# A change to a kernel

A Trainium2 kernel in raw Bass. Each change is traced through the code before it is run; then its result is given, and at the end why.

## The inputs

From the reference program:

~~~python
kernel_name = 'mk_xattn_ffn_d1_seqx_r2_69ca5d'
~~~

The reference program's inputs, by name, type and shape:

~~~text
x: float32 [1, 4096, 512]
ctx_768: float32 [1, 3202, 384]
mask_BxS_bf1: bool [1, 4096]
mask_BxS2_bf1: bool [1, 3202]
L0_xattn_Wq: float32 [512, 128]
L0_xattn_Wk: float32 [384, 128]
L0_xattn_Wv: float32 [384, 512]
L0_xattn_W_film_in: float32 [512, 1024]
L0_xattn_b_film_in: float32 [1024]
L0_xattn_W_film_out: float32 [512, 1024]
L0_xattn_b_film_out: float32 [1024]
L0_xattn_g_norm_in: float32 [512]
L0_xattn_b_norm_in: float32 [512]
L0_xattn_g_norm_out: float32 [512]
L0_xattn_b_norm_out: float32 [512]
L0_xattn_g_ffn: float32 [512]
L0_xattn_b_ffn: float32 [512]
L0_xattn_W1: float32 [512, 2048]
L0_xattn_b1: float32 [2048]
L0_xattn_W2: float32 [2048, 512]
L0_xattn_b2: float32 [512]
L0_xattn_log_dt: float32 [512]
L0_xattn_A_re: float32 [512, 64]
L0_xattn_A_im: float32 [512, 64]
L0_xattn_C_re: float32 [512, 64]
L0_xattn_C_im: float32 [512, 64]
L0_xattn_D_skip: float32 [512]
L0_xattn_mod_gate: float32 []
L0_ffn_w1: float32 [2048, 512]
L0_ffn_conv_w: float32 [2048, 1, 3]
L0_ffn_conv_b: float32 [2048]
L0_ffn_w2: float32 [512, 2048]
~~~

## The kernel

This version passes the check below. Parts that the changes do not touch are left out, as marked.

~~~python
import math
from contextlib import ExitStack
import numpy as np
import concourse.bass as bass
from concourse import mybir
F32 = mybir.dt.float32
BF16 = mybir.dt.bfloat16
F32R = mybir.dt.float32r
I32 = mybir.dt.int32
U8 = mybir.dt.uint8
ALU = mybir.AluOpType
ACT = mybir.ActivationFunctionType
AX = mybir.AxisListType
P = 128
T, D = 4096, 512
G, DV = 3202, 384
H, DH = 4, 32
# ... lines 18 to 21 left out
TILES = T // P
# ... lines 23 to 28 left out
SCALE = 1.0 / math.sqrt(DH)
SEGS = 22
SEG = -(-G // SEGS)
CAND = SEGS * 8
# ... lines 33 to 35 left out
BANK = 512
SCORE_CHUNKS = -(-G // BANK)
# ... lines 38 to 40 left out
    def sb(name, shape, dt=F32):
        return scope.enter_context(nc.sbuf_tensor(name, shape, dt))
# ... lines 43 to 45 left out
I8 = mybir.dt.int8
# ... lines 47 to 53 left out
def prepare(nc, sem, const, a, KT, mean, dram):
    scope, sb, ps = phase_scope(nc)
# ... lines 56 to 65 left out
    with scope:
# ... lines 67 to 115 left out
        with nc.Block() as block:
# ... lines 117 to 193 left out
            def _(pool):
# ... lines 195 to 199 left out
                def load_piece(m, k):
                    into = next_w[:, k] if m == 0 else next_w[:, k].rearrange("p (e d) -> p e d", e=4)
                    pool.dma_start(into, w1_p[k, :, :] if m == 0 else w2_p[k, :, :, :]).then_inc(s[f"next_in{k}"], 16)
# ... lines 203 to 415 left out
            def _(act):
                def std(q):
                    act.wait_ge(s["std_wanted"], q + 1)
                    nc.scalar.activation(rstd[:], mv[:, :, 1], ACT.Sqrt, bias=eps[:, 0:1]).then_inc(s["std_ready"], 1)
# ... lines 420 to 424 left out
                def high_keys(q):
                    n = key_count(q)
                    act.wait_ge(s["k_done"], q + 1)
                    for h in range(H):
# ... lines 429 to 431 left out
                def copy_turned(q):
                    if q:
                        act.wait_ge(s["q_done"], q)
                    for c in range(DC):
                        act.wait_ge(s["x_turned"], DC * q + c + 1)
                        nc.scalar.activation(xtT[:, c, :], tp[:, c, :], ACT.Copy).then_inc(s["xtT_ready"], 1)
                def copy_product(q):
                    if q in FILMS:
                        if q:
                            act.wait_ge(s["film_stored"], 16 * (q // 2))
                        for c in range(VC):
                            u = bank_use(q, c)
                            act.wait_ge(s["mp_done"], u + 1)
                            nc.scalar.activation(film[:, c, :], mp[u % 2][:], ACT.Copy, scale=gate[:, 0:1]).then_inc(s["mp_read"], 1)
# ... lines 446 to 451 left out
                def sizes_of(m):
                    for k in range(PIECES):
                        act.wait_ge(s[f"next_in{k}"], 16 * (m + 1))
                        act.drain()
                        nc.scalar.activation(junk[:], next_w[:, k], ACT.Abs, accum_out=sizes[:, m, k:k + 1]).then_inc(s["sized"], 1)
# ... lines 457 to 460 left out
                def scale(m):
                    act.wait_ge(s["inverse_ready"], m + 1)
                    for k in range(PIECES):
                        nc.scalar.activation(next_w[:, k], next_w[:, k], ACT.Identity, scale=inverse[:, m:m + 1], bias=plus_round[:, 0:1]).then_inc(s["scaled"], 1)
                def finish(m):
                    for k in range(PIECES):
# ... lines 467 to 470 left out
                        nc.scalar.activation(rounded[:, i % 2], next_w[:, k], ACT.Identity, bias=minus_round[:, 0:1]).then_inc(s["rounded"], 1)
# ... lines 472 to 487 left out
                copy_turned(0)
                base(1)
                copy_turned(1)
# ... lines 491 to 493 left out
                copy_turned(2)
                copy_total(0)
                copy_product(2)
                scale(0)
                base(3)
                copy_turned(3)
# ... lines 500 to 502 left out
                copy_turned(4)
# ... lines 504 to 506 left out
                copy_turned(5)
# ... lines 508 to 510 left out
                scale(1)
                base(6)
                copy_turned(6)
# ... lines 514 to 517 left out
                copy_turned(7)
# ... lines 519 to 521 left out
            def _(pe):
# ... lines 523 to 549 left out
                def product(q):
                    pe.wait_ge(s[f"ring_in{q % 2}"], 16 * (q // 2 + 1))
                    if q in FILMS:
                        for c in range(VC):
                            into = bank(bank_use(q, c))
                            for k in range(DC):
                                last = nc.tensor.matmul(into[:], lhsT=wvT[:, k, c * P:(c + 1) * P], rhs=ring[:, q % 2, k, :],
                                                        start=(k == 0), stop=(k == DC - 1))
                            last.then_inc(s["mp_done"], 1)
                    else:
                        into = bank(bank_use(q))
                        for k in range(DC):
                            last = nc.tensor.matmul(into[0:1, :], lhsT=offset[:, k:k + 1], rhs=ring[:, q % 2, k, :], start=(k == 0), stop=(k == DC - 1))
                        last.then_inc(s["mp_done"], 1)
                def total_size(m):
                    pe.wait_ge(s["sized"], PIECES * (m + 1))
                    into = bank(total_use(m))
                    for k in range(PIECES):
                        last = nc.tensor.matmul(into[:, 0:1], lhsT=every[:], rhs=sizes[:, m, k:k + 1], start=(k == 0), stop=(k == PIECES - 1))
# ... lines 569 to 581 left out
                    turn_x(q)
                    if q in TOTALS:
                        total_size(TOTALS.index(q))
                    product(q)
                    queries(q)
def attention(nc, sem, const, a, KT, dram):
    scope, sb, ps = phase_scope(nc)
    ident, ones = const["ident"], const["ones"]
    with scope:
        ctx = sb("ctx", [P, GC, DV])
        hidden = sb("hidden", [P, G], I8)
        S = sb("S", [P, 2, H, G])
# ... lines 594 to 600 stand in the diff
        count = sb("count", [P, H])
        expected = sb("expected", [P, H])
        zeros = sb("zeros", [P, H])
        sign_of_zero = sb("sign_of_zero", [P, H])
        flags = sb("flags", [1, H + 1])
        masked = sb("masked", [1, 1], I32)
        mrow = sb("mrow", [1, 1])
        tmask8 = sb("tmask8", [P, TILES], U8)
        tmask = sb("tmask", [P, TILES])
        nmax = sb("nmax", [P, H])
        etop = sb("etop", [P, H, TOP], BF16)
        den = sb("den", [P, H])
        lden = sb("lden", [P, H])
        ebias = sb("ebias", [P, 2, H])
        u = sb("u", [P, DV])
        score = [ps(f"score{k}", [P, 2, BANK]) for k in range(2)]
        tp = [ps(f"turn{k}", [P, 4, P]) for k in range(2)]
        up = ps("up", [P, BANK])
        fp = ps("fp", [P, BANK])
        mask8 = E[:, 0, :].bitcast(U8)[:, 0:G]
        signs = E[:, 0, :].bitcast(BF16)[:, 0:G]
        s = {n: sem("attn_" + n) for n in (
            "ctx_in", "mask_in", "tmask_ready", "zeros_set", "zero_signed", "expected_set", "q_in0", "q_in1", "score_done", "score_copied", "below_ready", "counted",
            "flags_done", "flags_copied", "tops_final", "lden_ready", "ebias_ready", "e_ready", "e_used", "summed01", "summed02", "summed", "last_summed", "turned",
            "turn_copied", "times_done", "u_copied", "u_stored", "passed")}
        PAIRS_OF_HEADS = (slice(1, 3), slice(0, 4, 3))
        EARLY, LATE = (1, 2), (3, 0)
        GROUPS = 2 * SCORE_CHUNKS
        TURNS = SCORE_CHUNKS
        UNROLL = 4
        FIRST = 3
        STEADY = TILES - 4
        def live(n):
            return not isinstance(n, int) or 0 <= n < TILES
        def chunk(j):
            return slice(j * BANK, min((j + 1) * BANK, G))
        def pair_of(h):
            return 0 if h in EARLY else 1
        def bank(p, j):
            return (p * SCORE_CHUNKS + j) % 2
        with nc.Block() as block:
            @block.sync
            def _(sp):
# ... lines 644 to 653 left out
                sp.wait_ge(s["mask_in"], 32)
                sp.dma_start(ctx[:, 0:GC - 1, :], a["ctx"][0:(GC - 1) * P, :].rearrange("(k p) c -> p k c", p=P)).then_inc(s["ctx_in"], 16)
                sp.dma_start(ctx[0:GLAST, GC - 1, :], a["ctx"][(GC - 1) * P:G, :]).then_inc(s["ctx_in"], 16)
                with sp.Fori(0, TILES // 2 - 1) as i:
                    for b in range(2):
                        sp.wait_ge(s["score_done"], GROUPS * (2 * i + b + 1))
                        load_queries(2 * i + b + 2, b)
            @block.gpsimd
            def _(pool):
                nc.gpsimd.memset(zeros[:], 0.0).then_inc(s["zeros_set"], 1)
                nc.gpsimd.memset(expected[:], float(G - 2 * TOP + 1))
                pool.drain()
# ... lines 666 to 673 stand in the diff
                                                ALU.add).then_inc(s["summed01"], 1)
                    if last:
                        return
                    pool.drain()
                    pool.wait_ge(s["e_used"], H * n + 6)
                    for j in range(SCORE_CHUNKS):
                        nc.gpsimd.tensor_tensor(S[:, b, 0, chunk(j)], S[:, b, 0, chunk(j)], S[:, b, 2, chunk(j)],
                                                ALU.add).then_inc(s["summed02"], 1)
                    pool.drain()
                    for j in range(SCORE_CHUNKS):
                        nc.gpsimd.tensor_tensor(S[:, b, 0, chunk(j)], S[:, b, 0, chunk(j)], S[:, b, 3, chunk(j)],
                                                ALU.add).then_inc(s["summed"], 1)
                with pool.Fori(0, TILES // 2 - 1) as i:
                    for b in range(2):
                        turn(2 * i + b, b)
                turn(TILES - 2, 0)
                turn(TILES - 1, 1, last=True)
            @block.vector
            def _(dve):
# ... lines 693 to 702 left out
                def segments(n, b, h):
                    dve.wait_ge(s["score_copied"], GROUPS * n + SCORE_CHUNKS * (pair_of(h) + 1) + 2)
                    dve.sem_inc(s["passed"], 1)
                    with dve.If(any_masked > 0):
                        nc.vector.scalar_tensor_tensor(S[:, b, h, :], hidden[:], MASKED, S[:, b, h, :], ALU.mult, ALU.add)
                        dve.drain()
                    for k in range(SEGS):
                        nc.vector.max(cand[:, h, 8 * k:8 * k + 8], S[:, b, h, k * SEG:min((k + 1) * SEG, G)])
                def keep_top(n, b, h):
                    dve.wait_ge(s["e_ready"], H * n + h + 1)
                    nc.vector.scalar_tensor_tensor(S[:, b, h, :], S[:, b, h, :], tops[:, b, h, TOP - 1:TOP], E[:, h % 2, :],
                                                   ALU.is_ge, ALU.mult).then_inc(s["e_used"], 1)
                def exact(b, h):
                    src, rest = S[:, b, h, :], E[:, 0, :]
# ... lines 717 to 723 left out
                    nc.vector.tensor_tensor(rest, rest, S[:, b, h, :], ALU.is_equal)
                    dve.drain()
                    nc.vector.scalar_tensor_tensor(S[:, b, h, :], rest, LOWEST, S[:, b, h, :], ALU.mult, ALU.add)
                    dve.drain()
                def thresholds(b, heads):
                    dve.drain()
                    for r in range(TOP // 8):
                        for h in heads:
                            nc.vector.max(tops[:, b, h, 8 * r:8 * r + 8], cand[:, h, :])
                        dve.drain()
                        if r < TOP // 8 - 1:
                            for h in heads:
                                nc.vector.match_replace(cand[:, h, :], tops[:, b, h, 8 * r:8 * r + 8], cand[:, h, :], LOWEST)
                            dve.drain()
                    for h in heads:
                        nc.vector.tensor_scalar(tied[:, h:h + 1], tops[:, b, h, TOP - 2:TOP - 1], tops[:, b, h, TOP - 1:TOP], 2.0 ** -100, ALU.subtract, ALU.is_lt)
                    dve.drain()
                    for h in heads:
                        last = nc.vector.tensor_scalar(below[:, h:h + 1], tied[:, h:h + 1], BEYOND, tops[:, b, h, TOP - 1:TOP], ALU.mult, ALU.subtract)
                    last.then_inc(s["below_ready"], 1)
                def check(n, b):
                    dve.wait_ge(s["flags_copied"], n + 1)
                    dve.sem_inc(s["passed"], 1)
                    some = dve.value_load(flags[0:1, H:H + 1].bitcast(I32), min_val=0, max_val=2 ** 31 - 1)
                    with dve.If(some > 0):
                        for h in range(H):
                            this = dve.value_load(flags[0:1, h:h + 1].bitcast(I32), min_val=0, max_val=2 ** 31 - 1)
                            with dve.If(this > 0):
                                exact(b, h)
                    dve.sem_inc(s["tops_final"], 1)
                def turn(n, b, first=False):
                    segments(n, b, 1)
                    segments(n, b, 2)
                    if not first:
                        check(n - 1, 1 - b)
                    thresholds(b, EARLY)
                    if not first:
                        keep_top(n - 1, 1 - b, 0)
                        keep_top(n - 1, 1 - b, 1)
                        keep_top(n - 1, 1 - b, 2)
                        keep_top(n - 1, 1 - b, 3)
                    segments(n, b, 3)
                    segments(n, b, 0)
                    thresholds(b, LATE)
                dve.sem_inc(s["e_used"], 2)
                turn(0, 0, first=True)
                for n in range(1, FIRST):
                    turn(n, n % 2)
# ... lines 772 to 778 stand in the diff
                dve.drain()
                for j in range(SCORE_CHUNKS):
                    nc.vector.tensor_tensor(S[:, 1, 2, chunk(j)], S[:, 1, 2, chunk(j)], S[:, 1, 3, chunk(j)], ALU.add)
                dve.drain()
                dve.wait_ge(s["summed01"], SCORE_CHUNKS * TILES)
                for j in range(SCORE_CHUNKS):
                    nc.vector.tensor_tensor(S[:, 1, 0, chunk(j)], S[:, 1, 0, chunk(j)], S[:, 1, 2, chunk(j)], ALU.add).then_inc(s["last_summed"], 1)
            @block.scalar
            def _(act):
                act.sem_inc(s["score_copied"], 2)
                act.sem_inc(s["turn_copied"], 2)
                act.sem_inc(s["u_stored"], 16)
                act.sem_inc(s["u_copied"], 1)
                def copy_scores(n, b, p, j):
                    act.wait_ge(s["score_done"], GROUPS * n + SCORE_CHUNKS * p + j + 1)
                    w = chunk(j).stop - chunk(j).start
                    nc.scalar.activation(S[:, b, PAIRS_OF_HEADS[p], chunk(j)], score[bank(p, j)][:, :, 0:w], ACT.Copy).then_inc(s["score_copied"], 1)
                def count_kept(n, b, h):
                    act.drain()
                    act.wait_ge(s["e_used"], H * n + 1)
# ... lines 799 to 804 stand in the diff
                def sums_of_exps(n, b):
                    act.wait_ge(s["tops_final"], n + 1)
                    nc.scalar.mul(nmax[:], tops[:, b, :, 0], -SCALE)
                    act.drain()
                    for h in range(H):
                        nc.scalar.activation(etop[:, h, :], tops[:, b, h, :], ACT.Exp, bias=nmax[:, h:h + 1], scale=SCALE,
                                             accum_out=den[:, h:h + 1])
                    act.drain()
                    nc.scalar.activation(lden[:], den[:], ACT.Ln, scale=float(H)).then_inc(s["lden_ready"], 1)
                def probabilities(n, b, h):
                    if h == 0:
                        act.wait_ge(s["ebias_ready"], n + 1)
                    act.wait_ge(s["e_used"], H * n + h + 1)
                    nc.scalar.activation(E[:, h % 2, :], S[:, b, h, :], ACT.Exp, bias=ebias[:, b, h:h + 1],
                                         scale=SCALE).then_inc(s["e_ready"], 1)
                def copy_turned(n, b, g):
                    act.wait_ge(s["turned"], TURNS * n + g + 1)
                    act.wait_ge(s["times_done"], TURNS * n + g + 1)
                    w = min(4, GC - 4 * g)
                    e = (TURNS * b + g) % 2
                    if g < TURNS - 1:
                        nc.scalar.activation(attnT[:, e], tp[e][:], ACT.Copy).then_inc(s["turn_copied"], 1)
                    else:
                        nc.scalar.activation(attnT[:, e, 0:w - 1, :], tp[e][:, 0:w - 1, :], ACT.Copy)
                        nc.scalar.activation(attnT[0:GLAST, e, w - 1, :], tp[e][0:GLAST, w - 1, :], ACT.Copy).then_inc(s["turn_copied"], 1)
                def copy_context(n):
                    act.wait_ge(s["times_done"], TURNS * (n + 1) + 2)
                    act.sem_inc(s["passed"], 1)
                    act.wait_ge(s["u_stored"], 16 * (n + 1))
                    act.sem_inc(s["passed"], 1)
                    nc.scalar.activation(u[:], up[:, 0:DV], ACT.Copy, scale=tmask[:, bass.ds(n, 1)]).then_inc(s["u_copied"], 1)
                    act.wait_ge(s["u_copied"], n + 2)
                    act.sem_inc(s["passed"], 1)
                    act.dma_start(dram["u"][bass.ts(n, P), :], u[:]).then_inc(s["u_stored"], 16)
                act.wait_ge(s["zeros_set"], 1)
                nc.scalar.activation(sign_of_zero[:], zeros[:], ACT.Sign, bias=zeros[:, 0:1]).then_inc(s["zero_signed"], 1)
                nc.scalar.preload_act_table_set("natural_log_exp_and_others")
                def turn(n, b):
                    if live(n - 1):
                        count_kept(n - 1, 1 - b, 0)
                    if live(n - 3):
                        copy_context(n - 3)
                    if live(n - 2):
                        copy_turned(n - 2, b, 0)
                    if live(n - 1):
                        copy_flags(n - 1)
                    if live(n):
                        copy_scores(n, b, 1, 0)
                    if live(n - 2):
                        copy_turned(n - 2, b, 1)
                    if live(n - 1):
                        sums_of_exps(n - 1, 1 - b)
                        probabilities(n - 1, 1 - b, 0)
                        probabilities(n - 1, 1 - b, 1)
                    if live(n - 2):
                        copy_turned(n - 2, b, 2)
                    if live(n):
                        copy_scores(n, b, 1, 1)
                    if live(n - 1):
                        probabilities(n - 1, 1 - b, 2)
                    if live(n - 2):
                        copy_turned(n - 2, b, 3)
                    if live(n - 1):
                        probabilities(n - 1, 1 - b, 3)
                    if live(n):
                        copy_scores(n, b, 1, 2)
                        copy_scores(n, b, 1, 3)
                    if live(n - 2):
                        copy_turned(n - 2, b, 4)
                    if live(n):
                        copy_scores(n, b, 1, 4)
                        copy_scores(n, b, 1, 5)
                        copy_scores(n, b, 1, 6)
                        count_kept(n, b, 1)
                        count_kept(n, b, 2)
                    if live(n - 2):
                        copy_turned(n - 2, b, 5)
                    if live(n + 1):
                        copy_scores(n + 1, 1 - b, 0, 0)
                        copy_scores(n + 1, 1 - b, 0, 1)
                        copy_scores(n + 1, 1 - b, 0, 2)
                        copy_scores(n + 1, 1 - b, 0, 3)
                        copy_scores(n + 1, 1 - b, 0, 4)
                        copy_scores(n + 1, 1 - b, 0, 5)
                        copy_scores(n + 1, 1 - b, 0, 6)
                    if live(n - 2):
                        copy_turned(n - 2, b, 6)
                    if live(n):
                        count_kept(n, b, 3)
                for n in range(-1, FIRST):
                    turn(n, n % 2)
                act.wait_ge(s["tmask_ready"], 1)
# ... lines 897 to 903 stand in the diff
            def _(pe):
                pe.sem_inc(s["times_done"], 2)
                def scores(n, b, p, j):
                    if p == 0 and j == 0:
                        pe.wait_ge(s[f"q_in{b}"], 16 * 4 * ((n - b) // 2 + 1) if isinstance(n, int) else 16 * 2 * (n - b) + 16 * 4)
                    if not isinstance(n, int) or n >= 2:
                        if p == 0:
                            pe.wait_ge(s["summed01"], SCORE_CHUNKS * (n - 2) + j + 1)
                            pe.wait_ge(s["summed02"], SCORE_CHUNKS * (n - 2) + j + 1)
                        else:
                            pe.wait_ge(s["summed"], SCORE_CHUNKS * (n - 2) + j + 1)
                    pe.wait_ge(s["score_copied"], GROUPS * n + SCORE_CHUNKS * p + j + 1)
                    w = chunk(j).stop - chunk(j).start
                    for part in range(2):
                        for e, h in enumerate((1, 2) if p == 0 else (0, 3)):
                            at = slice(h % 2 * 2 * DH, (h % 2 + 1) * 2 * DH)
                            last = nc.tensor.matmul(score[bank(p, j)][:, e, 0:w], lhsT=q[at, b, part, h // 2, :],
                                                    rhs=KT[at, h // 2, chunk(j)], start=(part == 0), stop=(part == 1))
                    last.then_inc(s["score_done"], 1)
                def flags(n):
                    pe.wait_ge(s["counted"], H * (n + 1))
                    if not live(n - 1):
                        pe.wait_ge(s["expected_set"], 1)
                    nc.tensor.matmul(fp[0:1, 0:H], lhsT=ones[:, 0:1], rhs=expected[:], start=True, stop=False)
                    nc.tensor.matmul(fp[0:1, 0:H], lhsT=ones[:, 0:1], rhs=count[:], start=False, stop=True).then_inc(s["flags_done"], 1)
                def turn_attention(n, b, g):
                    if isinstance(n, int) and n == TILES - 1:
                        pe.wait_ge(s["last_summed"], g + 1)
                    else:
                        pe.wait_ge(s["summed"], TURNS * n + g + 1)
                    pe.wait_ge(s["turn_copied"], TURNS * n + g + 1)
                    e = (TURNS * b + g) % 2
                    for c in range(4 * g, min(4 * g + 4, GC)):
                        w = P if c < GC - 1 else GLAST
                        last = nc.tensor.transpose(tp[e][0:w, c - 4 * g, :], S[:, b, 0, c * P:c * P + w], ident[:])
                    last.then_inc(s["turned"], 1)
                def times_context(n, b, g):
                    pe.wait_ge(s["turn_copied"], TURNS * n + g + 3)
                    if g == 0:
                        pe.wait_ge(s["u_copied"], n + 1)
                    e = (TURNS * b + g) % 2
                    for c in range(4 * g, min(4 * g + 4, GC)):
                        w = P if c < GC - 1 else GLAST
                        last = nc.tensor.matmul(up[:, 0:DV], lhsT=attnT[0:w, e, c - 4 * g, :], rhs=ctx[0:w, c, :],
                                                start=(c == 0), stop=(c == GC - 1))
                    last.then_inc(s["times_done"], 1)
                def turn(n, b):
                    if live(n):
                        scores(n, b, 1, 0)
                    if live(n - 1):
                        flags(n - 1)
                    if live(n - 2):
                        times_context(n - 2, b, 0)
                        turn_attention(n - 2, b, 2)
                    if live(n):
                        scores(n, b, 1, 1)
                    if live(n - 2):
                        turn_attention(n - 2, b, 3)
                    if live(n):
                        scores(n, b, 1, 2)
                    if live(n - 2):
                        times_context(n - 2, b, 1)
                    if live(n):
                        scores(n, b, 1, 3)
                    if live(n - 2):
                        turn_attention(n - 2, b, 4)
                        times_context(n - 2, b, 2)
                        turn_attention(n - 2, b, 5)
                    if live(n):
                        scores(n, b, 1, 4)
                        scores(n, b, 1, 5)
                    if live(n - 2):
                        turn_attention(n - 2, b, 6)
                    if live(n):
                        scores(n, b, 1, 6)
                    if live(n - 2):
                        times_context(n - 2, b, 3)
                        times_context(n - 2, b, 4)
                    if live(n + 1):
                        scores(n + 1, 1 - b, 0, 0)
                        scores(n + 1, 1 - b, 0, 1)
                        scores(n + 1, 1 - b, 0, 2)
                        scores(n + 1, 1 - b, 0, 3)
                        scores(n + 1, 1 - b, 0, 4)
                        scores(n + 1, 1 - b, 0, 5)
                        scores(n + 1, 1 - b, 0, 6)
                    if live(n - 2):
                        times_context(n - 2, b, 5)
                        times_context(n - 2, b, 6)
                    if live(n - 1):
                        turn_attention(n - 1, 1 - b, 0)
                        turn_attention(n - 1, 1 - b, 1)
                for n in range(-1, FIRST):
                    if n == 2:
                        pe.wait_ge(s["ctx_in"], 32)
                    turn(n, n % 2)
# ... lines 1000 to 1007 stand in the diff
    PIECE = 16
    with scope:
        u = sb("mod_u", [P, 2, DV])
        xt = sb("mod_xt", [P, 2, D])
        uT = sb("mod_uT", [P, 2, 2, VC, P], F32R)
        wf = sb("mod_wf", [P, VC, 2 * D])
        wf_parts = sb("mod_wf_parts", [P, 2, VC, 2 * D], F32R)
        wg = sb("mod_wg", [P, VC, D])
        wb = sb("mod_wb", [P, VC, D])
        gain = sb("mod_gain", [P, D])
        offset = sb("mod_offset", [P, D])
        fbg = sb("mod_fbg", [P, 2 * D])
# ... lines 1020 to 1034 left out
        x_by_channel = X[:].rearrange("p c d -> p (c d)").rearrange("p (d c) -> p d c", c=TILES)
# ... lines 1036 to 1038 left out
        with nc.Block() as block:
            @block.sync
            def _(sp):
# ... lines 1042 to 1051 left out
                for n in range(2, TILES):
# ... lines 1053 to 1100 left out
            def _(dve):
# ... lines 1102 to 1140 left out
                with dve.Fori(0, TILES // 2 - 1) as i:
# ... lines 1142 to 1145 left out
                low_u(TILES // 2 - 1, 1)
                stats_of(TILES // 2 - 1, 1)
                film(TILES // 2 - 1, 0)
                film(TILES // 2 - 1, 1)
                dve.drain()
            @block.scalar
            def _(act):
# ... lines 1153 to 1155 left out
                def root(m, b):
                    act.wait_ge(s["std_wanted"], 2 * m + b + 1)
                    nc.scalar.activation(rstd[:, b:b + 1], mv[:, b, 1:2], ACT.Sqrt, bias=eps2[:, 0:1], scale=1.0 + EPS).then_inc(s["std_ready"], 1)
# ... lines 1159 to 1170 left out
                with act.Fori(0, TILES // 2 - 1) as i:
# ... lines 1172 to 1174 left out
                high_u(TILES // 2 - 1, 1)
                root(TILES // 2 - 1, 1)
                act.wait_ge(s["tables_in"], 32)
            @block.tensor
            def _(pe):
# ... lines 1180 to 1203 left out
                with pe.Fori(0, TILES // 2 - 1) as i:
# ... lines 1205 to 1217 left out
CHUNKS = TILES
# ... lines 1219 to 1221 left out
def s4d(nc, sem, const, a, W, root, powers, first_tables, X, dram):
    scope, sb, ps = phase_scope(nc)
# ... lines 1224 to 1233 left out
    BLOCK = POWERS
    BLOCKS = CHUNKS // BLOCK
    BOTH = 2 * GP
    with scope:
        Q = first_tables + [sb(f"s4_Q{k}", [P, 2, GP, P + 1]) for k in range(2, RING)]
        S = sb("s4_S", [P, 2, 2, CHUNKS + 1, BOTH])
# ... lines 1240 to 1242 left out
        turn = sb("s4_turn", [P, BLOCK, 2, 2, BOTH])
# ... lines 1244 to 1269 left out
        with nc.Block() as block:
# ... lines 1271 to 1306 left out
            def _(pool):
# ... lines 1308 to 1323 left out
                def chunk_turn(G):
                    if G:
                        pool.wait_ge(s["S_ready"], 2 * G)
# ... lines 1327 to 1340 left out
            def _(dve):
# ... lines 1342 to 1372 left out
                def carry(first, halves):
                    G = first // 2
# ... lines 1375 to 1386 left out
                    dve.wait_ge(s["turn_ready"], G + 1)
# ... lines 1388 to 1434 left out
            def _(act):
# ... lines 1436 to 1439 left out
                def copy_states(g, k):
                    act.wait_ge(s["U_turned"], UG * g + k + 1)
                    first = GP * (g % 2) + UP * k
                    for part in range(2):
                        last = nc.scalar.activation(S[:, g // 2 % 2, part, 1:CHUNKS + 1, first:first + UP].rearrange("p c (q k) -> p q k c", k=SIDE),
                                                    stp[:, :, part].rearrange("p q (k c) -> p q k c", k=SIDE), ACT.Copy,
                                                    scale=-1.0 if part else 1.0)
                    last.then_inc(s["U_copied"], 1)
                def gather(g):
# ... lines 1449 to 1462 left out
                    nc.scalar.activation(Krow[:, P - 1:P], ksp[:, 0:1], ACT.Identity, bias=skip[:, g:g + 1]).then_inc(s["K_row"], 1)
# ... lines 1464 to 1591 left out
def feed_forward(nc, sem, const, a, mean, dram, both, passed_on):
    scope, sb, ps = phase_scope(nc)
# ... lines 1594 to 1598 left out
    with scope:
# ... lines 1600 to 1650 left out
        with nc.Block() as block:
# ... lines 1652 to 1759 left out
            def _(pool):
# ... lines 1761 to 1774 left out
                def bias(g):
# ... lines 1776 to 1804 left out
            def _(dve):
# ... lines 1806 to 1913 left out
                def turn(g):
# ... lines 1915 to 2034 left out
            def _(act):
# ... lines 2036 to 2044 left out
                def root(name, ready, g):
                    act.wait_ge(s[name + "_wanted"], QUAD + g if name == "sum" else g + 1)
                    nc.scalar.activation(rstd[name][:], mv[name][:, :, 1], ACT.Sqrt, bias=const["eps"][:, 0:1]).then_inc(s[ready], 1)
# ... lines 2048 to 2078 left out
                def turn(g):
                    for f in range(FC):
                        F = FC * g + f
                        if g == 0:
                            if f + 2 < FC:
                                high1(f + 2)
                            high2(f)
                        if F >= RING:
                            act.wait_ge(s["second_done"], F - RING + 1)
                        if F >= 2:
                            act.wait_ge(s["low_ready"], F - 1)
                        act.wait_ge(s["hidden"], F + 1)
                        nc.scalar.activation(whole[:, F % 2], fp[f % 2][:], ACT.Gelu, bias=b1[:, f:f + 1])
                        nc.scalar.activation(gelu[:, 0, F % RING], fp[f % 2][:], ACT.Gelu, bias=b1[:, f:f + 1]).then_inc(s["gelu_done"], 1)
                        if g + 1 < QUADS and f in TURN_U:
                            copy_u(g + 1, TURN_U.index(f))
                        if g and f in TURN_Q:
                            copy_q(g - 1, TURN_Q.index(f))
                        if g == 0 and f == FC - 1:
                            store_edges()
                        if g and f == 1:
                            root("out", "out_ready", g - 1)
                        if g and f == 6:
                            root("x", "x_root", g - 1)
                        if g + 1 < QUADS and f == 14:
                            root("sum", "sum_ready", g + 1)
                    if g + 1 < QUADS:
                        for k in range(QUAD):
                            copy_h(g + 1, k)
# ... lines 2108 to 2112 left out
                def first_root(k):
                    act.wait_ge(s["sum_wanted"], k + 1)
                    nc.scalar.activation(rstd["sum"][:, k:k + 1], mv["sum"][:, k, 1:2], ACT.Sqrt, bias=const["eps"][:, 0:1]).then_inc(s["sum_ready"], 1)
# ... lines 2116 to 2144 left out
            def _(pe):
# ... lines 2146 to 2219 left out
                def turn(g):
                    for f in range(FC):
                        F = FC * g + f
                        first(F)
                        if f >= 2:
                            second(F - 2)
                        if g + 1 < QUADS:
                            if f in TURN_U:
                                turn_u(g + 1, TURN_U.index(f))
                            if f in FILM:
                                film(g + 1, FILM.index(f))
                        if g and f in TURN_Q:
                            turn_q(g - 1, TURN_Q.index(f))
                    if g + 1 < QUADS:
                        turn_h(g + 1, 0)
                        turn_h(g + 1, 1)
                    second(FC * g + FC - 2)
                    if g + 1 < QUADS:
                        turn_h(g + 1, 2)
                        turn_h(g + 1, 3)
                    second(FC * g + FC - 1)
# ... lines 2241 to 2289 left out
def bit_feed_forward(nc, sem, const, a, mean, dram, out, both, passed_on):
    scope, sb, ps = phase_scope(nc)
    FC = HID // P
    JC = FC // 2
    STEP = BIT_STEP
# ... lines 2295 to 2302 left out
    with scope:
# ... lines 2304 to 2323 left out
        scale = sb("bf_scale", [P, 2, STEP])
# ... lines 2325 to 2347 left out
        with nc.Block() as block:
# ... lines 2349 to 2532 left out
            def _(act):
# ... lines 2534 to 2540 left out
                def first_tap(i):
# ... lines 2542 to 2546 left out
                    for e in range(2):
                        f = 2 * j + e
                        last = nc.scalar.activation(conv[:, j % DEEP, e, 0:w], hp[i % 2][:, e, 0:w], ACT.Identity, bias=tap_bias[:, f:f + 1],
                                                    scale=taps[:, f, 0:1])
# ... lines 2551 to 2563 left out
                def copy_scale(n):
# ... lines 2565 to 2567 left out
                    nc.scalar.activation(scale[:, n % 2, 0:QUAD * rows(n)], step_rows[:, 0:QUAD * rows(n)], ACT.Copy).then_inc(s["scale_ready"], 1)
                def round_up(n, j):
                    act.wait_ge(s["scaled"], JC * n + j + 1)
                    nc.scalar.activation(part(n, j), part(n, j), ACT.Identity, bias=rounding[:, 0:1]).then_inc(s["raised_up"], 1)
                def round_down(n, j):
# ... lines 2573 to 2577 left out
                    nc.scalar.activation(gq[:, n % 2, 2 * j:2 * j + 2, 0:QUAD * rows(n)], part(n, j), ACT.Identity,
                                         bias=rounding[:, 1:2]).then_inc(s["rounded"], 1)
# ... lines 2580 to 2688 left out
        def sb(name, shape, dt=F32):
            return whole.enter_context(nc.sbuf_tensor(name, shape, dt))
# ... lines 2691 to 2790 left out
~~~

## The check

Each version is built for the chip and then run in the instruction-level simulator with its race detector on. The run must end, and the outputs must be finite and agree with the reference within bounds. A version can fail by a data race, a semaphore race, a deadlock, NaN or inf, wrong values, a read of memory that it has not written, or a refusal by the build. The simulator fills memory that was never written with NaN and refuses most reads of bytes that still belong to an earlier tile.

## Change 1, to the kernel above

~~~diff
--- before.py
+++ after.py
@@ -594,7 +594,9 @@
         E = sb("E", [P, 2, G])
         attnT = sb("attnT", [P, 2, 4, P])
         q = sb("q", [P, 2, 2, H // 2, P], F32R)
-        cand = sb("cand", [P, H, CAND])
+        candidates = sb("cand", [P, -(-G // 4)])
+        cand = candidates[:, 0:H * CAND].rearrange("p (h k) -> p h k", h=H)
+        last_signs = candidates[:].bitcast(I8)[:, 0:G]
         tops = sb("tops", [P, 2, H, TOP])
         tied = sb("tied", [P, H])
         below = sb("below", [P, H])
@@ -666,8 +668,9 @@
                 pool.wait_ge(s["zero_signed"], 1)
                 nc.gpsimd.tensor_tensor(expected[:], expected[:], sign_of_zero[:], ALU.subtract).then_inc(s["expected_set"], 1)
                 def turn(n, b, last=False):
-                    pool.wait_ge(s["lden_ready"], n + 1)
-                    nc.gpsimd.tensor_tensor(ebias[:, b, :], nmax[:], lden[:], ALU.subtract).then_inc(s["ebias_ready"], 1)
+                    if not last:
+                        pool.wait_ge(s["lden_ready"], n + 1)
+                        nc.gpsimd.tensor_tensor(ebias[:, b, :], nmax[:], lden[:], ALU.subtract).then_inc(s["ebias_ready"], 1)
                     pool.wait_ge(s["e_used"], H * n + 4)
                     for j in range(SCORE_CHUNKS):
                         nc.gpsimd.tensor_tensor(S[:, b, 0, chunk(j)], S[:, b, 0, chunk(j)], S[:, b, 1, chunk(j)],
@@ -772,7 +775,17 @@
                 with dve.Fori(0, STEADY // UNROLL) as i:
                     for j in range(UNROLL):
                         turn(UNROLL * i + FIRST + j, (FIRST + j) % 2)
-                turn(TILES - 1, 1)
+                segments(TILES - 1, 1, 1)
+                segments(TILES - 1, 1, 2)
+                check(TILES - 2, 0)
+                thresholds(1, EARLY)
+                keep_top(TILES - 2, 0, 0)
+                keep_top(TILES - 2, 0, 1)
+                segments(TILES - 1, 1, 3)
+                segments(TILES - 1, 1, 0)
+                thresholds(1, LATE)
+                keep_top(TILES - 2, 0, 2)
+                keep_top(TILES - 2, 0, 3)
                 check(TILES - 1, 1)
                 for h in range(H):
                     keep_top(TILES - 1, 1, h)
@@ -799,6 +812,20 @@
                     act.wait_ge(s["below_ready"], 2 * n + (1 if h in EARLY else 2))
                     nc.scalar.activation(signs, S[:, b, h, :], ACT.Sign, bias=below[:, h:h + 1],
                                          accum_out=count[:, h:h + 1]).then_inc(s["counted"], 1)
+                def count_last(h, into):
+                    act.drain()
+                    if h in EARLY:
+                        act.wait_ge(s["e_used"], H * (TILES - 2) + 3)
+                        act.wait_ge(s["below_ready"], 2 * TILES - 1)
+                    else:
+                        act.wait_ge(s["below_ready"], 2 * TILES)
+                    nc.scalar.activation(into, S[:, 1, h, :], ACT.Sign, bias=below[:, h:h + 1],
+                                         accum_out=count[:, h:h + 1]).then_inc(s["counted"], 1)
+                def last_bias():
+                    act.drain()
+                    for h in range(H):
+                        last = nc.scalar.activation(ebias[:, 1, h:h + 1], lden[:, h:h + 1], ACT.Identity, bias=nmax[:, h:h + 1], scale=-1.0)
+                    last.then_inc(s["ebias_ready"], 1)
                 def copy_flags(n):
                     act.wait_ge(s["flags_done"], n + 1)
                     nc.scalar.activation(flags[0:1, 0:H], fp[0:1, 0:H], ACT.Copy, accum_out=flags[0:1, H:H + 1]).then_inc(s["flags_copied"], 1)
@@ -897,7 +924,47 @@
                 with act.Fori(0, STEADY // UNROLL) as i:
                     for j in range(UNROLL):
                         turn(UNROLL * i + FIRST + j, (FIRST + j) % 2)
-                for n in range(TILES - 1, TILES + 3):
+                n = TILES - 1
+                count_kept(n - 1, 0, 0)
+                copy_context(n - 3)
+                copy_turned(n - 2, 1, 0)
+                copy_flags(n - 1)
+                copy_scores(n, 1, 1, 0)
+                copy_turned(n - 2, 1, 1)
+                sums_of_exps(n - 1, 0)
+                probabilities(n - 1, 0, 0)
+                probabilities(n - 1, 0, 1)
+                copy_turned(n - 2, 1, 2)
+                copy_scores(n, 1, 1, 1)
+                copy_turned(n - 2, 1, 3)
+                copy_scores(n, 1, 1, 2)
+                copy_scores(n, 1, 1, 3)
+                copy_turned(n - 2, 1, 4)
+                copy_scores(n, 1, 1, 4)
+                copy_scores(n, 1, 1, 5)
+                copy_scores(n, 1, 1, 6)
+                count_last(1, signs)
+                count_last(2, signs)
+                copy_turned(n - 2, 1, 5)
+                act.wait_ge(s["counted"], H * n + 2)
+                probabilities(n - 1, 0, 2)
+                copy_turned(n - 2, 1, 6)
+                probabilities(n - 1, 0, 3)
+                count_last(3, last_signs)
+                count_last(0, last_signs)
+                copy_flags(n)
+                sums_of_exps(n, 1)
+                last_bias()
+                probabilities(n, 1, 0)
+                probabilities(n, 1, 1)
+                copy_context(n - 2)
+                copy_turned(n - 1, 0, 0)
+                probabilities(n, 1, 2)
+                copy_turned(n - 1, 0, 1)
+                probabilities(n, 1, 3)
+                for g in range(2, TURNS):
+                    copy_turned(n - 1, 0, g)
+                for n in range(TILES + 1, TILES + 3):
                     turn(n, n % 2)
                 act.wait_ge(s["u_stored"], 16 * (TILES + 1))
             @block.tensor
@@ -1000,8 +1067,35 @@
                 with pe.Fori(0, STEADY // UNROLL) as i:
                     for j in range(UNROLL):
                         turn(UNROLL * i + FIRST + j, (FIRST + j) % 2)
-                for n in range(TILES - 1, TILES + 2):
-                    turn(n, n % 2)
+                n = TILES - 1
+                scores(n, 1, 1, 0)
+                flags(n - 1)
+                times_context(n - 2, 1, 0)
+                turn_attention(n - 2, 1, 2)
+                scores(n, 1, 1, 1)
+                turn_attention(n - 2, 1, 3)
+                scores(n, 1, 1, 2)
+                times_context(n - 2, 1, 1)
+                scores(n, 1, 1, 3)
+                turn_attention(n - 2, 1, 4)
+                times_context(n - 2, 1, 2)
+                turn_attention(n - 2, 1, 5)
+                scores(n, 1, 1, 4)
+                scores(n, 1, 1, 5)
+                turn_attention(n - 2, 1, 6)
+                scores(n, 1, 1, 6)
+                for g in range(3, TURNS):
+                    times_context(n - 2, 1, g)
+                flags(n)
+                turn_attention(n - 1, 0, 0)
+                turn_attention(n - 1, 0, 1)
+                for g in range(TURNS):
+                    times_context(n - 1, 0, g)
+                    if g + 2 < TURNS:
+                        turn_attention(n - 1, 0, g + 2)
+                turn_attention(n, 1, 0)
+                turn_attention(n, 1, 1)
+                turn(TILES + 1, 1)
 def modulate(nc, sem, const, a, W, root_table, powers, first_tables, X, dram):
     scope, sb, ps = phase_scope(nc)
     GP = PART // 2
~~~

### Trace

1. The diff, in order.
 - Buffers: `cand` becomes a view of `candidates` [P, 801] fp32, and `last_signs` is an int8 view of the same bytes.
 - Pool: `turn(..., last=True)` drops the `lden_ready` wait and the write of `ebias`.
 - DVE: tile 31 is written out, with `keep_top(30, 0, 2)` and `(30, 0, 3)` moved behind `thresholds(1, LATE)`.
 - ACT helpers: `count_last` writes `signs` or `last_signs`, `count` and `counted`. `last_bias` writes `ebias[:, 1]` and `ebias_ready`.
 - ACT tail: turns 31 and 32 are written out, then `turn(33)` and `turn(34)`.
 - PE tail: turns 31 and 32 are written out, with `flags(31)` moved, then `turn(33)`.

2. Shapes. SEGS is 22, so CAND = 176 and H*CAND = 704 fp32 = 2816 bytes. The new tensor has ceil(3202/4) = 801 words = 3204 bytes. `last_signs` takes 3202 of them, in bounds, and `[:, 0:704]` splits into 4 x 176. Growth is 388 bytes per partition. The visible tensors are large: S 102464, ctx 39936 (26 blocks), E 25616, hidden 3202, and `attnT` and `q` 4096 each. KT looks like 25616. With small tensors this lands near 211 to 212 KB against about 212992. TOP, `const` and whatever else stays allocated are left out, so the total cannot be formed. This remains a risk that the printed lines neither show nor close.

3. Do the steady loops hand over correctly? FIRST = 3 and STEADY = 28, so they cover 3..30. Turn 30 ends with ACT `copy_scores(31, 1, 0, ·)` and `count_kept(30, 0, 3)`, and with PE `scores(31, 1, 0, ·)` and `turn_attention(29, 1, 0/1)`. The tails start with `count_kept(30, 0, 0)` and `scores(31, 1, 1, 0)`. Nothing is skipped or repeated.

4. Is E[:, 0] free when `count_last(1, signs)` writes it? `e_used` starts at 2, and `keep_top(30, 0, 0)` brings it to 2+120+1 = 123. The wait is H*30+3 = 123, and that is the reader of E[:, 0]. `below_ready` 63 is `thresholds(1, EARLY)` of tile 31, after both masks and `check(30)`. The second count follows `act.drain()`. `probabilities(30, 0, 2)` then overwrites E[:, 0] behind `act.wait_ge(s["counted"], H * n + 2)` = 126, which is 124 plus the two early counts. It is ordered.

5. Can `last_signs` overwrite live candidates? `count_last(3)` waits for `below_ready` 64. That increment sits on the last `tensor_scalar` of `thresholds(1, LATE)`, after the drains behind every `max` and `match_replace` on `cand`. No printed DVE line reads `cand` later; the middle of `exact` is left out, but its named operands are `S[:, b, h, :]` and `E[:, 0, :]`. The count for head 0 follows a drain. Sign values fit int8, and the count leaves through the fp32 `accum_out`.

6. Are `below`, `count` and `flags` overwritten too soon? `check(30)` waits for `flags_copied` 31, which follows `flags_done` 31 and `counted` 124. So tile 30's counts have read `below` before tile 31's thresholds write it. ACT runs `copy_flags(30)` before `count_last`, so PE has read the old `count`. The late thresholds write columns 3 and 0 while ACT may read 1 and 2. These bytes are disjoint.

7. Does `ebias_ready` now have competing increments? Pool gives 31, for tiles 0..30. ACT waits for 31 in `probabilities(30, 0, 0)` before its own increment makes 32, so the two sources are ordered. That same wait proves that Pool has read `nmax` and `lden` before `sums_of_exps(31)` rewrites them. In `last_bias`, `act.drain()` follows the Ln, and the result is -lden + nmax, Pool's value. ScalarE instructions are FIFO, the increment is on the fourth write, and `probabilities(31, 1, 0)` waits for 32. Identity is filler in every table set, by the Trainium skill's ScalarE page.

8. Pool's last turn. It waits for `e_used` 128 = 2+124+2, `keep_top(31, 1)`, so heads 0 and 1 are final. For tile 30 the waits 124 and 126 mean `keep_top(30, 1)` and `(30, 3)`, unchanged by the later issue of the pair.

9. Can the new DVE order deadlock? DVE needs `score_copied` for `segments(31, 1, 3)`. ACT reaches those copies before any wait on late `keep_top`. `count_last(1)` needs only `keep_top(30, 0)` and the early thresholds. `probabilities(30, 0, 2)` needs 123 and `(30, 0, 3)` needs 124, both reached before the late segments. DVE then takes tile 30 heads 2 and 3, and `check(31)` needs `flags_copied` 32.

10. PE against ACT in turn 31. PE `scores` 3 needs the copy of j=1, which ACT issues after `copy_turned(29, 1, 2)`; that one needs `turned` g=2 and `times_done` 206 = 2+203+1, both earlier on PE. `copy_turned` 3 needs times g=1, before `scores` 3. `copy_turned` 4 needs times g=2 and turn g=4, before `scores` 4. `scores` 6 needs the copy of j=4, which follows. After `scores` 6, PE issues times 3 and 4; ACT `copy_turned` 5 and 6 need exactly those. Times 6 needs `copy_turned(29, 1, 6)`, which ACT issues before `count_last(3)`. `flags(31)` then waits for `counted` 128, reached by `count_last(0)`. No cycle appears.

11. The end. `turn_attention(30, 0, 0/1)` need `turn_copied` 211 and 212; 2+210 = 212 is present. `times_context(30, 0, 0)` needs `u_copied` 31, given by `copy_context(29)`, whose wait `times_done` 212 is met. The PE loop pairs times g with turn g+2, both on 213+g, and ACT's copy g waits for times g-2. `turn_attention(31, 1, 0/1)` need 218 and 219; tile 30 ends at 219. `turn(33, 1)` does tile 31, and ACT turns 33 and 34 copy contexts 30 and 31. `u_stored` reaches 16*33, the final wait.

12. E at tile 31. `probabilities(31, 1, 0)` waits for 125, `keep_top(30, 2)`, and head 1 for 126, `keep_top(30, 3)`. The scratch use of E[:, 0] in `exact` precedes `tops_final` 32, which `sums_of_exps(31)` waits for, and `exact` ends in a drain.

13. Weighing. No certain fault was found. The riskiest new access is the int8 write over `cand`, closed by `act.wait_ge(s["below_ready"], 2 * TILES)`. The reuse of E[:, 0] by the early counts and `probabilities(30, 0, 2)` is closed by the waits at 123 and 126. What remains open is the 388 bytes of space and the hidden part of `exact`. The forecast is that the version passes.

Verdict before the run: it passes the check (chance of passing: 85 in 100).

### Result

The version passed the check. It also gave the right result on a Trainium2 chip.

## Why change 1 passed

A near version failed with a data race:

~~~text
RaceCondition: Single-core race (core 0)
READ(attnT) without proper synchronization with prior op WRITE(attnT) which is Activation instruction #1361, but this READ is only synchronized with Activation instructions through #1360.
Prior Instruction I-5284 : ACT Activation wait:S[attn_times_done]>=219 out=[dt.float32@attnT_set:[[1024, 128], [1, 512]]] in=[dt.float32@turn0_set:[[512, 128], [1, 512]], 0, 1, 0] func=ActivationFunctionType.Copy  update:S[attn_turn_copied]++1
[cut]
~~~

From that version to this one (the hunks that bear on the fault; 7 others are left out):

~~~diff
--- before.py
+++ after.py
@@ -1077,5 +1096,5 @@
                 turn_attention(n, 1, 0)
                 turn_attention(n, 1, 1)
-                turn(TILES + 1, 0)
+                turn(TILES + 1, 1)
 def modulate(nc, sem, const, a, W, root_table, powers, first_tables, X, dram):
     scope, sb, ps = phase_scope(nc)
~~~

The easiest place to break is the parity in the rewritten tail. ACT still runs `turn(n, n % 2)` for n = 33, so `copy_turned(31, 1, 1)` picks slot e = (7*1+1)%2 = 0 and `copy_turned(31, 1, 0)` picks slot 1. PE must use the same b, because `e = (TURNS * b + g) % 2` chooses the `attnT` half while the wait counts copies only.

The passing line is `turn(TILES + 1, 1)`. With it, `times_context(31, 1, 0)` waits for `turn_copied` 217+0+3 = 220. That count starts at 2, so 220 is the completion of copy g=0, and PE reads slot 1, which that copy wrote.

The near version had `turn(TILES + 1, 0)`. The same wait then guarded a read of slot 0, which copy g=1 writes. The message names that write: `attn_times_done>=219` is 7*31+1+1, from `turn0_set` into `attnT` with no slot offset printed. The read was synchronized one ACT instruction short, through #1360. The reader is cut off, so it is likely `times_context(31, 0, 0)`.

The deciding rule is the message's: a read must be ordered after the write of its bytes. The slot arithmetic comes from the code.

The int8 write over `cand` is held by `act.wait_ge(s["below_ready"], 2 * TILES)`. The early counts in E[:, 0] are held by the `e_used` wait at 123 and the `counted` wait at 126.

The trace in hindsight. Steps 4, 5, 7 and 9 to 12 carried the forecast; their recounted values hold: 123, 126, 128, 206, 212, 219 and 16*33. The gap is in step 11: "`turn(33, 1)` does tile 31" gives the right argument but never computes the `attnT` slot on PE against ACT, which is where the near version raced. Step 13 therefore named other accesses as the riskiest. Step 2's "near 211 to 212 KB" and its KT size were guesses over left-out allocations, and step 5 leaned on the left-out middle of `exact`. The result settles that the build found space and that the checker saw no race through those hidden lines in the simulated run. The separate chip run gave the right result.

To carry over. When a loop tail is unrolled by hand and buffer halves depend on a passed parity, compute the slot on both the writing and the reading engine for each remaining call; a counting wait that is met does not show that it guards the half being read.
